# A change to a kernel

A Trainium2 kernel in raw Bass. Each change is traced through the code before it is run; then its result is given, and at the end why.

## The inputs

From the reference program:

~~~python
kernel_name = 'mk_xattn_seq_d4_seqx_r2_4c1af9'
~~~

The reference program's inputs, by name, type and shape:

~~~text
x: float32 [8, 512, 512]
ctx_2048: float32 [8, 512, 1024]
mask_S_fk1: float32 [512]
mask_S_fk0: float32 [512]
L0_xattn_Wq: float32 [512, 1024]
L0_xattn_Wk: float32 [1024, 1024]
L0_xattn_Wv: float32 [1024, 1024]
L0_xattn_Wo: float32 [1024, 512]
L0_xattn_bo: float32 [512]
L0_xattn_token_indices_A: int32 [2]
L0_xattn_token_indices_B: int32 [2]
L1_xattn_wq: float32 [512, 512]
L1_xattn_wk: float32 [1024, 128]
L1_xattn_wv: float32 [1024, 128]
L1_xattn_wo: float32 [512, 512]
L1_xattn_norm_w: float32 [512]
L2_xattn_wq: float32 [512, 512]
L2_xattn_wk: float32 [1024, 128]
L2_xattn_wv: float32 [1024, 128]
L2_xattn_wo: float32 [512, 512]
L2_xattn_norm_w: float32 [512]
L3_xattn_wq: float32 [512, 512]
L3_xattn_wk: float32 [1024, 128]
L3_xattn_wv: float32 [1024, 128]
L3_xattn_wo: float32 [512, 512]
L3_xattn_norm_w: float32 [512]
~~~

## The kernel

This version passes the check below. Parts that the changes do not touch are left out, as marked.

~~~python
from contextlib import ExitStack
import concourse.bass as bass
from concourse import mybir
P = 128
W = 512
F32 = mybir.dt.float32
F32R = mybir.dt.float32r
I32 = mybir.dt.int32
ALU = mybir.AluOpType
ACT = mybir.ActivationFunctionType
AX = mybir.AxisListType
B = 8
C = 512
CT = 1024
S = 512
INNER0 = 1024
INNER = 512
KV = 128
LAYERS = 3
PROJ = INNER0 + LAYERS * KV
KT = S // P
QT = S // P
CK = C // P
EPS = 1e-5
SUPPRESS = 20.0
DMA = 16
SHIFT = 96
BIAS = 64
def as_f32(ap):
    return ap.bitcast(F32)
def project_context(nc, name, ctx_t, weights, scratch, is_k):
    KC = CT // P
    VP = 3
    WB = PROJ // P if is_k else KT * VP
    NCH = KC // 2
    CHUNK_AT = {2 * j + 1: j for j in range(NCH)}
    with ExitStack() as mem:
        def sb(n, shape, dt):
            return mem.enter_context(nc.sbuf_tensor(f"{name}_{n}", shape, dt))
        def sem(n):
            return mem.enter_context(nc.semaphore(f"{name}_{n}"))
# ... lines 42 to 47 left out
        ps = mem.enter_context(nc.psum_tensor(f"{name}_ps", [P, 2, W], F32))
# ... lines 49 to 57 left out
        def chunk_view(j):
            return raw[:, j % 2, 0:2 * S].rearrange("p (k s) -> p k s", k=2)
        def width(n):
            return W if is_k or n % VP < 2 else LAYERS * KV
        def raw_count(b, j):
            return b * (DMA * NCH // 2) + DMA * (KC // 2 + j // 2 + 1)
        block = mem.enter_context(nc.Block())
        @block.gpsimd
        def _(pool):
            for credit in (taken, *stored):
                pool.sem_inc(credit, 1)
        @block.sync
        def _(sp):
            def load(b, place, j):
                sp.wait_ge(lo_done, place * NCH + KC + j - 1)
                src = ctx_t[b].rearrange("(k p) s -> p k s", p=P)
                sp.dma_start(chunk_view(j), src[:, 2 * j:2 * j + 2, :]).then_inc(raw_in[j % 2], DMA)
# ... lines 75 to 80 left out
            with sp.Fori(0, B // 2) as bb:
                for par in range(2):
                    b = bb * 2 + par
                    for n in range(WB):
# ... lines 85 to 91 left out
                        src = out[m % 2][:, :, 0:width(n)]
                        sp.dma_start(dst, as_f32(src) if is_k else src).then_inc(stored[m % 2], DMA)
                        if n in CHUNK_AT:
                            load((b + 1) % B, b + 1, CHUNK_AT[n])
# ... lines 96 to 98 left out
        def _(act):
            def round_chunk(place, par, j):
                act.wait_ge(raw_in[j % 2], raw_count(place, j))
                act.activation(c_hi[par][:, 2 * j:2 * j + 2, :], chunk_view(j), ACT.Copy).then_inc(hi_done, 1)
# ... lines 103 to 107 left out
            with act.Fori(0, B // 2) as bb:
                for par in range(2):
                    b = bb * 2 + par
                    for n in range(WB):
# ... lines 112 to 116 left out
                        if n in CHUNK_AT:
                            round_chunk(b + 1, 1 - par, CHUNK_AT[n])
        @block.vector
        def _(dve):
            def rest_chunk(place, par, j):
                dve.wait_ge(hi_done, place * NCH + KC + j + 1)
                dve.tensor_tensor(c_lo[par][:, 2 * j:2 * j + 2, :], chunk_view(j),
                                  as_f32(c_hi[par][:, 2 * j:2 * j + 2, :]), ALU.subtract).then_inc(lo_done, 1)
            for k in range(KC):
                dve.wait_ge(hi_done, k + 1)
                dve.tensor_tensor(w_lo[:, k, :], raw[:, k % 2, :], as_f32(w_hi[:, k, :]), ALU.subtract)\
                    .then_inc(lo_done, 1)
            for j in range(NCH):
                rest_chunk(0, 0, j)
            with dve.Fori(0, B // 2) as bb:
                for par in range(2):
                    b = bb * 2 + par
                    for n in range(WB):
                        m = par * WB + n
                        if is_k:
                            dve.wait_ge(out_hi, b * WB + n + 1)
                            dve.tensor_tensor(out[m % 2][:, 1, :], ps[:, m % 2, :], as_f32(out[m % 2][:, 0, :]),
                                              ALU.subtract).then_inc(out_lo, 1)
                        if n in CHUNK_AT:
                            rest_chunk(b + 1, 1 - par, CHUNK_AT[n])
        @block.tensor
        def _(pe):
# ... lines 144 to 165 left out
class Kind:
    def __init__(self, layers, inner, head, shared_kv):
        self.layers = layers
        self.d = head
        self.T = inner // P
        self.H = P // head
        self.shared = shared_kv
        self.PASS = 4 * head // P
        self.NS = self.H // 2 * KT
        self.M = self.H * QT
        self.KHEADS = 1 if shared_kv else self.H
        assert self.M == 2 * self.NS and self.T % RING == 0
RING = 4
AHEAD = 3
def attention_layers(nc, name, kind, x_in, x_out, k_scratch, v_scratch, wq, wo, norm_w=None, bias=None):
    L, d, T, H, NS, M, PASS = kind.layers, kind.d, kind.T, kind.H, kind.NS, kind.M, kind.PASS
    N = L * B
    has_norm = norm_w is not None
    scale = d ** -0.5
    UT = T // RING
    PRE = KT - 1 if has_norm else KT
    SUMS = (PRE - 1) * (H // 2)
    LATE = 1 if has_norm else 0
    XAT = (8,) if has_norm else (3, 6)
    OUT_AT = (2, 3, 5, NS - 1) if has_norm else (1, 2, 3)
    PARTS, EARLY = 4, (3 if has_norm else 2)
    SPLIT_AT = T - AHEAD
    XT = CK if has_norm else CK // 2
    XC = CK // XT
    SQ = CK
    MS = 1 + PARTS
    EARLIER = 1 if has_norm else 0
    LOAD_AT = 2 if has_norm else 0
    RS = 4 if kind.shared else 1
    RES = 4 if kind.shared else 2
    UR = CK // RES
    with ExitStack() as mem:
        def sb(n, shape, dt):
            return mem.enter_context(nc.sbuf_tensor(f"{name}_{n}", shape, dt))
        def sem(n):
            return mem.enter_context(nc.semaphore(f"{name}_{n}"))
# ... lines 207 to 217 left out
        a_lo = sb("a_lo", [P, T, S], F32R)
        q_ops = sb("q_ops", [P, RING, H, PASS, S], F32R)
        k_ops = sb("k_ops", [P, RING, kind.KHEADS, PASS, S], F32R)
        v = sb("v", [P, KT, P], F32)
        probs = sb("probs", [P, NS, 2, S], F32)
        sums = sb("sums", [P, H // 2, 2, S], F32) if has_norm else probs[:, 0:H // 2]
        stage = sb("stage", [P, 2, S], F32)
        results = sb("results", [P, RES, S], F32) if has_norm else stage
        max_cols = sb("max_cols", [P, P + QT], F32)
        ident = sb("ident", [P, P], F32)
        ones = sb("ones", [P, P if has_norm else d], F32)
        if has_norm:
            w_raw = sb("w_raw", [P, 1, 4 * W], F32)
            qf = sb("qf", [P, S], F32)
            inv = sb("inv", [P, S], F32)
            sq = sb("sq", [P, CK, S], F32)
            ms = sb("ms", [P, 2, S], F32)
            nw = sb("nw", [P, CK], F32)
        else:
            w_raw = probs[:, 0:4].rearrange("p (a b) c s -> p a (b c s)", a=2)
            bo_cols = sb("bo_cols", [P, C // P], F32)
            spare = probs[:, 0:4].rearrange("p a c s -> p (a c) s")
            hit = spare[0:1, 0:4, :]
            mrow, brow = spare[0:2, 4, :], spare[0:2, 5, :]
            key_no, key_no_i = spare[0:1, 6, :], spare[0:1, 7, :].bitcast(I32)
            b_hi, b_lo = brow.bitcast(F32R), stage[0:2, 0, :].bitcast(F32R)
            ind = [stage[0:1, 1, :].bitcast(F32R), hit[:, 3, :].bitcast(F32R)]
            tok_i = v[0:1, 0, 0:4].bitcast(I32)
            tok, tok_w = v[0:1, 0, 4:8], v[0:1, 0, 8:12]
        ps = mem.enter_context(nc.psum_tensor(f"{name}_ps", [P, 8, W], F32))
        MAXB, OUTB, DENB = (4, 5), 6, 7
        TURNB, QB, SUMB = 4, 5, 5
        OB = (4, 5, 2, 3)
        consts = sem("consts")
        consts_v = sem("consts_v")
        rows_in = sem("rows_in")
        brow_step = sem("brow_step")
        bias_rows = sem("bias_rows")
        rows_set = sem("rows_set")
        w_in = [sem(f"w_in{i}") for i in range(2)]
        nw_in = sem("nw_in")
        w_rounded = sem("w_rounded")
        w_split = sem("w_split")
        x_in_s = sem("x_in")
        x_hi_done = sem("x_hi_done")
# ... lines 263 to 291 left out
        def bank(i):
            return ps[:, i, :]
        def k_head(h):
            return 0 if kind.shared else h
        def rows(p):
            return SHIFT if p == PASS - 1 else P
        def place(it, t):
            return (it + 1, t - T) if t >= T else (it, t)
        def ring_count(it, t):
            return it * UT + t // RING + 1
        WCH = 2 * T * P * CK // (4 * W)
        HALF = WCH // 2
        def chunk(w, c):
            src = w.rearrange("(k p) n -> p k n", p=P)
            n = src.shape[1] // HALF
            return src[:, (c % HALF) * n:(c % HALF + 1) * n, :]
        def raw_chunk(c, slot):
            n = (CK if c < HALF else T) // HALF
            return w_raw[:, slot, :].rearrange("p (k n) -> p k n", k=n), range((c % HALF) * n, (c % HALF + 1) * n)
        block = mem.enter_context(nc.Block())
        X0 = P - d
        @block.sync
        def _(sp):
            def load_k(it, t, n=None):
                s = t % RING
                b, l = (0, 0) if n is None else (n % B, n // B)
                for i, part in enumerate((0, 1, 0)):
                    at = (i * d) % P
                    dst = as_f32(k_ops[at:at + d, s, :, (i * d) // P, :])
                    if kind.shared:
                        src = k_scratch[b, INNER0 // P + l, part][t * d:(t + 1) * d, :]
                        src = src.rearrange("(h p) s -> p h s", h=1)
                    else:
                        src = k_scratch[b, t, part].rearrange("(h p) s -> p h s", h=H)
                    sp.dma_start(dst, src).then_inc(k_in[s], DMA)
            def load_q(it, t):
                s = t % RING
                sp.wait_ge(q_lo, it * T + t + 1)
                for h in range(H):
                    for i, part in enumerate((qn_hi, qn_hi, qn_lo)):
                        at = (i * d) % P
                        sp.dma_start(as_f32(q_ops[at:at + d, s, h, (i * d) // P, :]),
                                     as_f32(part[h * d:(h + 1) * d, :])).then_inc(q_in[s], DMA)
            def load_v(t, n=None):
                b, l = (0, 0) if n is None else (n % B, n // B)
                src = v_scratch[b].rearrange("k p n -> p k n")
                if kind.shared:
                    sp.dma_start(v[:, :, :], src[:, :, bass.ds(INNER0 + l * KV, KV)]).then_inc(v_in, DMA)
                else:
                    sp.dma_start(v[:, :, :], src[:, :, t * P:(t + 1) * P]).then_inc(v_in, DMA)
            def load_x(b, c):
                src = x_in[b].rearrange("(k p) s -> p k s", p=P)[:, c * XT:(c + 1) * XT, :]
                sp.dma_start(x_raw[:, :, :], src).then_inc(x_in_s, DMA)
            load_x(0, 0)
            if has_norm:
                sp.dma_start(nw[:, :], norm_w[0]).then_inc(nw_in, DMA)
                sp.dma_start(w_raw[:, 0, :].rearrange("p (k n) -> p k n", k=CK), chunk(wq[0], 0)).then_inc(w_in[0], DMA)
            else:
                sp.dma_start(bo_cols[:, :], bias["bo"]).then_inc(rows_in, DMA)
                for i, m in enumerate(("mask_a", "mask_b")):
                    sp.dma_start(spare[i:i + 1, 4, :], bias[m].rearrange("(a s) -> a s", a=1)).then_inc(rows_in, DMA)
                for i, m in enumerate(("tok_a", "tok_b")):
                    sp.dma_start(tok_i[:, 2 * i:2 * i + 2], bias[m].rearrange("(a s) -> a s", a=1))\
                        .then_inc(rows_in, DMA)
                sp.wait_ge(bias_rows, 6)
                sp.wait_ge(consts_v, 4)
                def spread(row):
                    n = row.shape[0]
                    return as_f32(row).rearrange("r (a s) -> r a s", a=1).broadcast_to((n, RING * H, S))
                q_rows = as_f32(q_ops[:, :, :, PASS - 1, :]).rearrange("p s h n -> p (s h) n")
                k_rows = as_f32(k_ops[:, :, :, PASS - 1, :]).rearrange("p s h n -> p (s h) n")
                sp.dma_start(q_rows[BIAS:BIAS + 2], spread(b_hi)).then_inc(rows_set, DMA)
                sp.dma_start(q_rows[BIAS + 2:BIAS + 4], spread(b_lo)).then_inc(rows_set, DMA)
                for i in range(4):
                    sp.dma_start(k_rows[BIAS + i:BIAS + i + 1], spread(ind[i % 2])).then_inc(rows_set, DMA)
                sp.wait_ge(rows_set, 6 * DMA)
                for c in range(WCH):
                    if c >= 2:
                        sp.wait_ge(w_split, c - 1)
                    if 2 <= c <= XC:
                        sp.wait_ge(x_split, c - 1)
                        load_x(0, c - 1)
                    dst, ks = raw_chunk(c, c % 2)
                    sp.dma_start(dst, chunk((wq if c < HALF else wo)[0], c)).then_inc(w_in[c % 2], DMA)
            for t in range(AHEAD):
                load_k(0, t)
            load_v(0)
            if has_norm:
                sp.wait_ge(x_split, 1)
                sp.wait_ge(sq_step, 1)
                load_x(1, 0)
                sp.wait_ge(w_split, 1)
                sp.dma_start(w_raw[:, 0, :].rearrange("p (k n) -> p k n", k=T), chunk(wo[0], 1))                    .then_inc(w_in[0], DMA)
            for t in range(AHEAD):
                load_q(0, t)
            with sp.Fori(0, N) as it:
                nxt = (it + 1) % N
                for t in range(T):
                    sp.wait_ge(scored, 1 + (it * T + t) * NS)
                    it_q, t_q = place(it, t + AHEAD)
                    load_k(it_q, t_q, it if t + AHEAD < T else nxt)
                    if t == LOAD_AT:
                        sp.wait_ge(x_split, (it + 1 + EARLIER) * XC)
                        for i in range(RES):
                            sp.wait_ge(stored[i], 1 + it * (UR * DMA))
                        load_x((it + 1 + EARLIER) % B, 0)
                    if t == 0 and has_norm:
                        with sp.If(it % B == B - 1):
                            sp.wait_ge(w_split, 2 * (it // B) + 2)
                            sp.dma_start(w_raw[:, 0, :].rearrange("p (k n) -> p k n", k=CK),
                                         chunk(wq[nxt // B], 0)).then_inc(w_in[0], DMA)
                            sp.dma_start(nw[:, :], norm_w[nxt // B]).then_inc(nw_in, DMA)
                    if t == LOAD_AT and has_norm:
                        with sp.If(it % B == B - 1):
                            sp.wait_ge(w_split, 2 * (it // B) + 3)
                            sp.dma_start(w_raw[:, 0, :].rearrange("p (k n) -> p k n", k=T),
                                         chunk(wo[nxt // B], 1)).then_inc(w_in[0], DMA)
                    if t == SPLIT_AT:
                        for c in range(1, XC):
                            sp.wait_ge(x_split, (it + 1) * XC + c)
                            load_x(nxt % B, c)
                    if t == T - 1:
                        src = x_in[it % B]
                        sp.wait_ge(added, CK + it * CK)
                        if not has_norm:
                            sp.wait_ge(x_split, (it + 2) * XC)
                        for o in range(RS):
                            sp.dma_start(x_res[:, o, :], src[o * P:(o + 1) * P, :]).then_inc(res_in[o], DMA)
                    if not kind.shared:
                        sp.wait_ge(pv, 1 + (it * T + t + 1) * KT)
                        load_v((t + 1) % T, it if t + 1 < T else nxt)
# ... lines 423 to 427 left out
                for o in range(CK):
                    sp.wait_ge(added, CK + it * CK + o + 1)
                    sp.dma_start(x_out[it % B][o * P:(o + 1) * P, :], results[:, o % RES, :])                        .then_inc(stored[o % RES], DMA)
                    if o + RS < CK:
                        sp.dma_start(x_res[:, (o + RS) % RS, :],
                                     x_in[it % B][(o + RS) * P:(o + RS + 1) * P, :])\
                            .then_inc(res_in[(o + RS) % RS], DMA)
                load_q(it + 1, AHEAD - 1)
            for i in range(RES):
                sp.wait_ge(stored[i], 1 + N * UR * DMA)
            sp.wait_ge(x_in_s, (N + 1 + EARLIER) * XC * DMA)
            if has_norm:
                sp.wait_ge(w_in[0], (2 * L + 2) * DMA)
                sp.wait_ge(nw_in, (L + 1) * DMA)
            for t in range(AHEAD):
                sp.wait_ge(k_in[t], ring_count(N, t) * (3 * DMA))
                sp.wait_ge(q_in[t], ring_count(N, t) * (3 * H * DMA))
            sp.wait_ge(v_in, (N + 1 if kind.shared else N * T + 1) * DMA)
        @block.gpsimd
        def _(pool):
            for credit in (scored, pv, normed, *stored):
                pool.sem_inc(credit, 1)
            pool.sem_inc(added, CK)
            pool.memset(ident[:, :], 0.0).then_inc(consts, 1)
            pool.wait_ge(consts, 1)
            pool.affine_select(out=ident[:, :], in_=ident[:, :], compare_op=ALU.not_equal, fill=1.0, base=0,
                               pattern=[[-1, P]], channel_multiplier=1).then_inc(consts, 1)
            if not has_norm:
                pool.iota(key_no_i, pattern=[[1, S]], base=0, channel_multiplier=0).then_inc(consts, 1)
            def sum_squares(n):
                for k in range(1, CK):
                    pool.wait_ge(sq_step, n * SQ + k)
                    pool.tensor_tensor(sq[:, 0, :], sq[:, 0, :], sq[:, k, :], ALU.add).then_inc(sq_step, 1)
            def sum_probs(it, t):
                for i in range(1, PRE):
                    for hp in range(H // 2):
                        n = i * (H // 2) + hp
                        if n == H // 2 and not has_norm:
                            pool.wait_ge(pv, 1 + (it * T + t) * KT + 1)
                        if i > 1:
                            pool.wait_ge(summed, (it * T + t) * SUMS + n - H + 1)
                        pool.wait_ge(exped, (it * T + t) * NS + n + 1)
                        pool.tensor_tensor(sums[:, hp], (probs if i == 1 else sums)[:, hp], probs[:, n], ALU.add)                            .then_inc(summed, 1)
            def rest_q(it, t):
                if has_norm:
                    pool.wait_ge(q_hi, it * T + t + 1)
                    pool.tensor_tensor(qn_lo[:, :], qf[:, :], as_f32(qn_hi[:, :]), ALU.subtract).then_inc(q_lo, 1)
            def rest_output(it, t):
                pool.wait_ge(o_hi, it * T + t + 1)
                pool.tensor_tensor(a_lo[:, t, :], stage[:, t % 2, :], as_f32(a_hi[:, t, :]), ALU.subtract)\
                    .then_inc(o_lo, 1)
            if has_norm:
                sum_squares(0)
            for t in range(AHEAD):
                rest_q(0, t)
            if has_norm:
                sum_squares(1)
            with pool.Fori(0, N) as it:
                for t in range(T):
                    sum_probs(it, t)
# ... lines 488 to 491 left out
                    if has_norm and t == T - 1:
                        sum_squares(it + 2)
                    rest_q(*place(it, t + AHEAD))
        @block.scalar
        def _(act):
            def round_chunk(c, slot, count, l=0):
                act.wait_ge(w_in[slot], count * DMA)
                raw, ks = raw_chunk(c, slot)
                if c < HALF and has_norm:
                    act.wait_ge(nw_in, (l + 1) * DMA)
                for i, k in enumerate(ks):
                    if c < HALF and has_norm:
                        ins = act.activation(wq_hi[:, k, :], raw[:, i, :], ACT.Copy, scale=nw[:, k:k + 1])
                    else:
                        ins = act.activation((wq_hi if c < HALF else wo_hi)[:, k, :], raw[:, i, :], ACT.Copy)
                ins.then_inc(w_rounded, 1)
            def round_x(n, c):
                act.wait_ge(x_in_s, (n * XC + c + 1) * DMA)
                act.activation(x_hi[:, c * XT:(c + 1) * XT, :], x_raw[:, :, :], ACT.Copy).then_inc(x_hi_done, 1)
            def squares(n):
                act.wait_ge(x_in_s, (n + 1) * DMA)
                act.activation(sq[:, :, :], x_raw[:, :, :], ACT.Square).then_inc(sq_step, 1)
            def inv_rms(n):
                act.wait_ge(ms_step, MS * (n + 1))
                act.activation(inv[:, :], ms[:, 1, :], ACT.Sqrt, scale=scale * scale).then_inc(inv_done, 1)
            def round_q(it, t, first=False):
                if has_norm:
                    act.wait_ge(q_taken, it * T + t + 1)
                else:
                    act.wait_ge(q_proj, it * T + t + 1)
                if not first:
                    it_p, t_p = (it, t - 1) if t > 0 else (it - 1, T - 1)
                    act.wait_ge(q_in[t_p % RING], ring_count(it_p, t_p) * (3 * H * DMA))
                if has_norm:
                    act.activation(qn_hi[:, :], qf[:, :], ACT.Copy).then_inc(q_hi, 1)
                else:
                    act.activation(qn_hi[:, :], bank(QB), ACT.Copy, scale=scale).then_inc(q_hi, 1)
            def shift(it, t):
                act.wait_ge(turned, it * T + t + 1)
                for h in range(H):
                    ins = act.activation(q_ops[SHIFT:SHIFT + 1, t % RING, h, PASS - 1, :],
                                         ps[32 * h:32 * h + 1, TURNB, :], ACT.Copy)
                ins.then_inc(shifted, 1)
            def round_output(it, t):
                act.wait_ge(normed, 1 + it * T + t + 1)
                act.activation(a_hi[:, t, :], stage[:, t % 2, :], ACT.Copy).then_inc(o_hi, 1)
            if has_norm:
                round_x(0, 0)
                squares(0)
                round_chunk(0, 0, 1)
                inv_rms(0)
            else:
                for c in range(WCH):
                    round_chunk(c, c % 2, c // 2 + 1)
                    if c < XC:
                        round_x(0, c)
            for t in range(AHEAD - LATE):
                round_q(0, t, first=(t == 0))
            shift(0, 0)
            if has_norm:
                squares(1)
            with act.Fori(0, N) as it:
                for t in range(T):
                    for s in range(NS):
                        act.wait_ge(scored, 1 + (it * T + t) * NS + s + 1)
                        act.activation(probs[:, s], ps[:, 2 * (s % 2):2 * (s % 2) + 2, :], ACT.Exp)\
                            .then_inc(exped, 1)
                        if t == SPLIT_AT and s in ((3,) if has_norm else (1, 3)):
                            round_x(it + 1, 0 if has_norm else s // 2)
                        if has_norm and t == T - 1 and s == NS - 1:
                            squares(it + 2)
                        if has_norm and t == 1 and s == NS - 1:
                            act.wait_ge(q_taken, (it + 1) * T)
                            inv_rms(it + 1)
                        if has_norm and s == 1:
                            round_q(*place(it, t - 1 + AHEAD))
                        if t > 0 and s == NS // 2:
                            round_output(it, t - 1)
                        if has_norm and t == 0 and s == NS // 2:
                            with act.If(it % B == 0):
                                round_chunk(1, 0, 2 * (it // B) + 2)
                        if has_norm and t == SPLIT_AT and s == NS // 2:
                            with act.If(it % B == B - 1):
                                round_chunk(0, 0, 2 * (it // B) + 3, it // B + 1)
                    shift(*place(it, t + 1))
                    if not has_norm:
                        round_q(*place(it, t + AHEAD))
                    if t == T - 1:
                        round_output(it, t)
            if has_norm:
                round_q(N, AHEAD - 1)
        @block.vector
        def _(dve):
            dve.memset(max_cols[:, :], 0.0).then_inc(consts_v, 1)
            dve.memset(ones[:, :], 1.0).then_inc(consts_v, 1)
            dve.memset(as_f32(q_ops[X0:P, :, :, PASS - 1, :]), 0.0).then_inc(consts_v, 1)
            dve.memset(as_f32(k_ops[X0:P, :, :, PASS - 1, :]), 0.0).then_inc(consts_v, 1)
            dve.wait_ge(consts_v, 4)
            dve.memset(as_f32(k_ops[SHIFT:SHIFT + 1, :, :, PASS - 1, :]), 1.0).then_inc(consts_v, 1)
            if not has_norm:
                dve.wait_ge(rows_in, 5 * DMA)
                dve.wait_ge(consts, 3)
                step = [0]
                def then(ins):
                    step[0] += 1
                    ins.then_inc(brow_step, 1)
                    dve.wait_ge(brow_step, step[0])
                then(dve.tensor_scalar(brow, mrow, -1.0, 1.0, ALU.mult, ALU.add))
                then(dve.tensor_scalar(mrow, brow, -SUPPRESS, None, ALU.mult))
                dve.tensor_copy(b_hi, mrow).then_inc(bias_rows, 1)
                dve.wait_ge(bias_rows, 1)
                dve.tensor_tensor(b_lo, mrow, as_f32(b_hi), ALU.subtract).then_inc(bias_rows, 1)
                then(dve.tensor_copy(tok[:, :], tok_i[:, :]))
                then(dve.tensor_scalar(tok_w[:, :], tok[:, :], 0.0, float(S), ALU.is_lt, ALU.mult))
                then(dve.tensor_tensor(tok[:, :], tok[:, :], tok_w[:, :], ALU.add))
                then(dve.tensor_copy(key_no, key_no_i))
                for i in range(4):
                    then(dve.tensor_scalar(hit[:, i, :], key_no, tok[:, i:i + 1], None, ALU.is_equal))
                then(dve.tensor_tensor(hit[:, 0, :], hit[:, 0, :], hit[:, 1, :], ALU.max))
                then(dve.tensor_tensor(hit[:, 2, :], hit[:, 2, :], hit[:, 3, :], ALU.max))
                then(dve.tensor_scalar(hit[:, 1, :], hit[:, 2, :], -1.0, 1.0, ALU.mult, ALU.add))
                dve.tensor_tensor(ind[0], hit[:, 0, :], hit[:, 1, :], ALU.mult).then_inc(bias_rows, 2)
                dve.tensor_copy(ind[1], hit[:, 2, :]).then_inc(bias_rows, 2)
            def rest_chunk(c, slot, count):
                dve.wait_ge(w_rounded, count)
                raw, ks = raw_chunk(c, slot)
                hi, lo = (wq_hi, wq_lo) if c < HALF else (wo_hi, wo_lo)
                for i, k in enumerate(ks):
                    if c < HALF and has_norm:
                        ins = dve.scalar_tensor_tensor(out=lo[:, k, :], in0=raw[:, i, :], scalar=nw[:, k:k + 1],
                                                       in1=as_f32(hi[:, k, :]), op0=ALU.mult, op1=ALU.subtract)
                    else:
                        ins = dve.tensor_tensor(lo[:, k, :], raw[:, i, :], as_f32(hi[:, k, :]), ALU.subtract)
                ins.then_inc(w_split, 1)
            def mean_square(n):
                dve.wait_ge(ssum_done, n + 1)
                dve.tensor_scalar(ms[:, 0, :], bank(SUMB), 1.0 / C, EPS, ALU.mult, ALU.add).then_inc(ms_step, 1)
            def invert_mean_square(n, i):
                w = S // PARTS
                if i == 0:
                    dve.wait_ge(ms_step, MS * n + 1)
                dve.reciprocal(ms[:, 1, i * w:(i + 1) * w], ms[:, 0, i * w:(i + 1) * w]).then_inc(ms_step, 1)
            def take_q(it, t, first=False):
                if has_norm:
                    dve.wait_ge(q_proj, it * T + t + 1)
                    if not first:
                        dve.wait_ge(q_lo, it * T + t)
                    dve.wait_ge(inv_done, it + 1)
                    dve.tensor_tensor(qf[:, :], bank(QB), inv[:, :], ALU.mult).then_inc(q_taken, 1)
                else:
                    dve.wait_ge(q_hi, it * T + t + 1)
                    dve.scalar_tensor_tensor(out=qn_lo[:, :], in0=bank(QB), scalar=scale, in1=as_f32(qn_hi[:, :]),
                                             op0=ALU.mult, op1=ALU.subtract).then_inc(q_lo, 1)
            def reduce_max(it, t, n):
                dve.wait_ge(smax, (it * T + t) * M + n + 1)
                col = n % QT + 32 * (n // QT)
                dve.tensor_reduce(max_cols[:, col:col + 1], bank(MAXB[n % 2]),
                                  AX.X, ALU.max, negate=True).then_inc(reduced, 1)
            def split_x(n, c):
                dve.wait_ge(x_hi_done, n * XC + c + 1)
                dve.tensor_tensor(x_lo[:, c * XT:(c + 1) * XT, :], x_raw[:, :, :],
                                  as_f32(x_hi[:, c * XT:(c + 1) * XT, :]), ALU.subtract).then_inc(x_split, 1)
            def reciprocals(it, t, parts):
                n = S // PARTS
                for i in parts:
                    if i == 0:
                        dve.wait_ge(den_done, it * T + t + 1)
                        if not has_norm and t < 2:
                            dve.wait_ge(stored[t], 1 + it * (2 * DMA))
                        if t >= 2:
                            dve.wait_ge(o_lo, it * T + t - 1)
                    dve.reciprocal(stage[:, t % 2, i * n:(i + 1) * n], bank(DENB)[:, i * n:(i + 1) * n])                        .then_inc(recip_done, 1)
            def normalise(it, t):
                dve.wait_ge(recip_done, (it * T + t + 1) * PARTS)
                dve.tensor_tensor(stage[:, t % 2, :], bank(OUTB), stage[:, t % 2, :], ALU.mult).then_inc(normed, 1)
            if has_norm:
                split_x(0, 0)
                rest_chunk(0, 0, 1)
                mean_square(0)
                for i in range(PARTS):
                    invert_mean_square(0, i)
            else:
                for c in range(WCH):
                    rest_chunk(c, c % 2, c + 1)
                    if c < XC:
                        split_x(0, c)
            for t in range(AHEAD):
                take_q(0, t, first=(t == 0))
            for n in range(M):
                reduce_max(0, 0, n)
            with dve.Fori(0, N) as it:
                for t in range(T):
                    for n in range(M):
                        reduce_max(*place(it, t + 1), n)
                        if has_norm and t == 0 and n == NS:
                            mean_square(it + 1)
                        if has_norm and t == 0 and NS < n <= NS + PARTS:
                            invert_mean_square(it + 1, n - NS - 1)
                        if t > 0 and n == 0:
                            if not has_norm:
                                reciprocals(it, t - 1, range(PARTS - 1, PARTS))
                            else:
                                normalise(it, t - 1)
                        if t > 0 and n == 1 and not has_norm:
                            normalise(it, t - 1)
                        if t == SPLIT_AT and n in XAT:
                            split_x(it + 1, XAT.index(n))
                        if has_norm and t == 0 and n == M // 2:
                            with dve.If(it % B == 0):
                                rest_chunk(1, 0, 2 * (it // B) + 2)
                        if has_norm and t == SPLIT_AT and n == M // 2 + 2:
                            with dve.If(it % B == B - 1):
                                rest_chunk(0, 0, 2 * (it // B) + 3)
                    reciprocals(it, t, range(EARLY))
                    take_q(*place(it, t + AHEAD))
                    if t < T - 1:
                        reciprocals(it, t, range(EARLY, PARTS - 1 + LATE))
# ... lines 709 to 723 left out
        def _(pe):
            bank_q = q_taken if has_norm else q_lo
            def sum_squares(n):
                pe.wait_ge(sq_step, (n + 1) * SQ)
                pe.matmul(bank(SUMB), ones[:, :], sq[:, 0, :], start=True, stop=True).then_inc(ssum_done, 1)
            def project_q(it, t, tiles=range(CK), first=False):
                if t == 0 and 0 in tiles:
                    pe.wait_ge(x_split, (it + 1) * XC)
                if t == 0 and 0 in tiles and has_norm:
                    pe.wait_ge(ms_step, MS * it + 1)
                    if not first:
                        pe.wait_ge(w_split, 2 * (it // B) + 1)
                for k in tiles:
                    for i, (w, x) in enumerate(((wq_hi, x_hi), (wq_hi, x_lo), (wq_lo, x_hi))):
                        last = pe.matmul(bank(QB), w[:, k, t * P:(t + 1) * P], x[:, k, :],
                                         start=(k == 0 and i == 0), stop=(k == CK - 1 and i == 2))
                if CK - 1 in tiles:
                    last.then_inc(q_proj, 1)
            def maxima(it, t, n):
                s = t % RING
                if n == 0:
                    pe.wait_ge(k_in[s], ring_count(it, t) * (3 * DMA))
                    pe.wait_ge(q_in[s], ring_count(it, t) * (3 * H * DMA))
                elif n >= 2:
                    pe.wait_ge(reduced, (it * T + t) * M + n - 1)
                h, q = n // QT, n % QT
                for p in range(PASS):
                    last = pe.matmul(bank(MAXB[n % 2]), q_ops[0:rows(p), s, h, p, q * P:(q + 1) * P],
                                     k_ops[0:rows(p), s, k_head(h), p, :], start=(p == 0), stop=(p == PASS - 1))
                last.then_inc(smax, 1)
            def turn(it, t):
                pe.wait_ge(reduced, (it * T + t + 1) * M)
                for q in range(QT):
                    last = pe.transpose(ps[:, TURNB, q * P:(q + 1) * P], max_cols[:, q:q + P], ident[:, :])
                last.then_inc(turned, 1)
            def scores(it, t, n):
                s, kt, hp = t % RING, n // (H // 2), n % (H // 2)
                if n == 0:
                    pe.wait_ge(shifted, it * T + t + 1)
                if n >= 2:
                    pe.wait_ge(exped, (it * T + t) * NS + n - 1)
                for j in range(2):
                    h = 2 * hp + j
                    for p in range(PASS):
                        last = pe.matmul(bank(2 * (n % 2) + j), k_ops[:, s, k_head(h), p, kt * P:(kt + 1) * P],
                                         q_ops[:, s, h, p, :], start=(p == 0), stop=(p == PASS - 1))
                last.then_inc(scored, 1)
            def outputs(it, t, kt):
# ... lines 772 to 784 left out
                last.then_inc(pv, 1)
            def denominators(it, t):
                pe.wait_ge(summed, (it * T + t + 1) * SUMS)
                for kt in (0, *range(PRE, KT)):
                    for h in range(H):
                        last = pe.matmul(ps[h * d:(h + 1) * d, DENB, :], ones[:, 0:d],
                                         probs[:, kt * (H // 2) + h // 2, h % 2, :] if kt else sums[:, h // 2, h % 2, :],
                                         start=(kt == 0), stop=(kt == 0 if PRE == KT else kt == KT - 1),
                                         skip_group_check=True)
                last.then_inc(den_done, 1)
            def project_out(o, tiles):
                for t in tiles:
                    for i, (w, a) in enumerate(((wo_hi, a_hi), (wo_hi, a_lo), (wo_lo, a_hi))):
                        last = pe.matmul(bank(OB[o]), w[:, t, o * P:(o + 1) * P], a[:, t, :],
                                         start=(t == 0 and i == 0), stop=(t == T - 1 and i == 2))
                if T - 1 in tiles:
                    last.then_inc(o_proj, 1)
            pe.wait_ge(consts, 2)
            pe.wait_ge(consts_v, 5)
            if has_norm:
                sum_squares(0)
                pe.wait_ge(w_split, 1)
            else:
                pe.wait_ge(w_split, WCH)
                pe.wait_ge(rows_set, 6 * DMA)
            for t in range(AHEAD):
                if t > 0:
                    pe.wait_ge(bank_q, t)
                project_q(0, t, first=(t == 0))
            for n in range(M):
                if n == 1:
                    pe.wait_ge(bank_q, AHEAD)
                maxima(0, 0, n)
            turn(0, 0)
            with pe.Fori(0, N) as it:
                for t in range(T):
                    for n in range(H // 2):
                        if t == 0 and n == 1:
                            pe.wait_ge(added, CK + it * CK)
                        scores(it, t, n)
                    if t == 0 and H == 2:
                        pe.wait_ge(added, CK + it * CK - 2)
                    for r in range(NS):
# ... lines 828 to 834 left out
                        if t == 0 and r == 0 and H == 2:
                            pe.wait_ge(added, CK + it * CK)
                        if H // 2 + r < NS and not (r == 0 and has_norm):
                            scores(it, t, H // 2 + r)
                        if r == 0:
                            pe.wait_ge(bank_q, it * T + t + AHEAD)
                        if not summing:
                            maxima(*place(it, t + 1), 2 * r + 1)
                        if r == 0 and has_norm:
                            scores(it, t, H // 2)
                        if r in OUT_AT and not (r == NS - 1 and has_norm):
                            outputs(it, t, OUT_AT.index(r))
                        if summing:
                            pe.wait_ge(ms_step, MS * (it + 1) + 1)
                            maxima(*place(it, t + 1), 2 * r + 1)
                    if not has_norm:
                        outputs(it, t, KT - 1)
                    else:
                        denominators(it, t)
                    turn(*place(it, t + 1))
                    if has_norm:
                        project_q(*place(it, t + AHEAD))
                    else:
                        project_q(*place(it, t + AHEAD), tiles=range(CK // 2))
                        denominators(it, t)
                        project_q(*place(it, t + AHEAD), tiles=range(CK // 2, CK))
                if has_norm:
                    pe.wait_ge(w_split, 2 * (it // B) + 2)
                pe.wait_ge(o_lo, (it + 1) * T - 1)
                pe.wait_ge(shifted, (it + 1) * T + 1)
                project_out(0, range(T - 1))
                pe.wait_ge(bank_q, (it + 1) * T + AHEAD)
                project_out(1, range(T - 1))
                pe.wait_ge(o_lo, (it + 1) * T)
                project_out(0, [T - 1])
                project_out(1, [T - 1])
                pe.wait_ge(exped, (it + 1) * (T * NS))
                for o in range(2, CK):
                    project_out(o, range(T))
def build(nc, a, out):
    k_scratch = nc.dram_tensor("k_scratch", (B, PROJ // P, 2, P, S), F32, kind="Internal").ap()
    v_scratch = nc.dram_tensor("v_scratch", (B, KT, P, PROJ), F32, kind="Internal").ap()
    project_context(nc, "kp", a["ctx_t"], a["wk"], k_scratch, True)
    project_context(nc, "vp", a["ctx_t"], a["wv"], v_scratch, False)
    bias = dict(bo=a["bo"], mask_a=a["mask_a"], mask_b=a["mask_b"], tok_a=a["tok_a"], tok_b=a["tok_b"])
    attention_layers(nc, "a0", Kind(1, INNER0, 64, False), a["x_t"], out, k_scratch, v_scratch,
                     a["wq0"], a["wo0"], bias=bias)
    attention_layers(nc, "a1", Kind(LAYERS, INNER, 32, True), out, out, k_scratch, v_scratch,
                     a["wq"], a["wo"], norm_w=a["norm_w"])
def kernel(**inputs):
    import numpy as np
# ... lines 886 to 888 left out
    arrays = {
# ... lines 890 to 894 left out
        "wo0": inputs["L0_xattn_Wo"][None],
        "wq": np.stack([inputs[f"L{i}_xattn_wq"] for i in own]),
        "wo": np.stack([inputs[f"L{i}_xattn_wo"] for i in own]),
        "norm_w": np.stack([inputs[f"L{i}_xattn_norm_w"].reshape(CK, P).T for i in own]),
# ... lines 899 to 906 left out
    aps = {n: nc.dram_tensor(f"in_{n}", x.shape, mybir.dt.from_np(x.dtype), kind="ExternalInput").ap()
           for n, x in arrays.items()}
    out = nc.dram_tensor("out_t", (B, C, S), F32, kind="ExternalOutput").ap()
# ... lines 910 to 913 left out
~~~

## The check

Each version is built for the chip and then run in the instruction-level simulator with its race detector on. The run must end, and the outputs must be finite and agree with the reference within bounds. A version can fail by a data race, a semaphore race, a deadlock, NaN or inf, wrong values, a read of memory that it has not written, or a refusal by the build. The simulator fills memory that was never written with NaN and refuses most reads of bytes that still belong to an earlier tile. The race detector takes semaphore waits and drains, with what follows from them, as order. Queue order serves between TensorE's matmuls and transposes, except in the row-tile case below; on another engine it does not order a compute instruction's write after an earlier compute instruction's read, whatever the distance. It also counts as data races, when nothing orders them, two engines on one PSUM bank and 32-partition quadrant, reads included; two matmuls from different row tiles of one tiling mode into one bank and quadrant; and two Pool instructions in which different Q7 cores both read or both write the same 16 partitions, the cores being counted from each operand's start partition. A wait on an engine's compute instruction covers its earlier compute instructions. Most reads of SBUF or PSUM bytes last written under another tensor's name are refused, padding included.

## Change 1, to the kernel above

~~~diff
--- before.py
+++ after.py
@@ -241,7 +241,7 @@
             mrow, brow = spare[0:2, 4, :], spare[0:2, 5, :]
             key_no, key_no_i = spare[0:1, 6, :], spare[0:1, 7, :].bitcast(I32)
             b_hi, b_lo = brow.bitcast(F32R), stage[0:2, 0, :].bitcast(F32R)
-            ind = [stage[0:1, 1, :].bitcast(F32R), hit[:, 3, :].bitcast(F32R)]
+            ind = [stage[0:1, 1, :].bitcast(F32R), key_no.bitcast(F32R)]
             tok_i = v[0:1, 0, 0:4].bitcast(I32)
             tok, tok_w = v[0:1, 0, 4:8], v[0:1, 0, 8:12]
         ps = mem.enter_context(nc.psum_tensor(f"{name}_ps", [P, 8, W], F32))
@@ -353,8 +353,12 @@
                 for i, m in enumerate(("tok_a", "tok_b")):
                     sp.dma_start(tok_i[:, 2 * i:2 * i + 2], bias[m].rearrange("(a s) -> a s", a=1))\
                         .then_inc(rows_in, DMA)
+                for t in range(AHEAD):
+                    load_k(0, t)
                 sp.wait_ge(bias_rows, 6)
                 sp.wait_ge(consts_v, 4)
+                sp.wait_ge(consts, 4)
+                sp.dma_start(raw_chunk(0, 0)[0], chunk(wq[0], 0)).then_inc(w_in[0], DMA)
                 def spread(row):
                     n = row.shape[0]
                     return as_f32(row).rearrange("r (a s) -> r a s", a=1).broadcast_to((n, RING * H, S))
@@ -365,7 +369,7 @@
                 for i in range(4):
                     sp.dma_start(k_rows[BIAS + i:BIAS + i + 1], spread(ind[i % 2])).then_inc(rows_set, DMA)
                 sp.wait_ge(rows_set, 6 * DMA)
-                for c in range(WCH):
+                for c in range(1, WCH):
                     if c >= 2:
                         sp.wait_ge(w_split, c - 1)
                     if 2 <= c <= XC:
@@ -373,8 +377,9 @@
                         load_x(0, c - 1)
                     dst, ks = raw_chunk(c, c % 2)
                     sp.dma_start(dst, chunk((wq if c < HALF else wo)[0], c)).then_inc(w_in[c % 2], DMA)
-            for t in range(AHEAD):
-                load_k(0, t)
+            if has_norm:
+                for t in range(AHEAD):
+                    load_k(0, t)
             load_v(0)
             if has_norm:
                 sp.wait_ge(x_split, 1)
@@ -454,6 +459,8 @@
                                pattern=[[-1, P]], channel_multiplier=1).then_inc(consts, 1)
             if not has_norm:
                 pool.iota(key_no_i, pattern=[[1, S]], base=0, channel_multiplier=0).then_inc(consts, 1)
+                pool.wait_ge(consts, 3)
+                pool.memset(as_f32(k_ops[X0:SHIFT, :, :, PASS - 1, :]), 0.0).then_inc(consts, 1)
             def sum_squares(n):
                 for k in range(1, CK):
                     pool.wait_ge(sq_step, n * SQ + k)
@@ -541,12 +548,16 @@
                 round_chunk(0, 0, 1)
                 inv_rms(0)
             else:
-                for c in range(WCH):
+                for c in range(HALF):
                     round_chunk(c, c % 2, c // 2 + 1)
                     if c < XC:
                         round_x(0, c)
             for t in range(AHEAD - LATE):
                 round_q(0, t, first=(t == 0))
+                if not has_norm and HALF + t < WCH:
+                    round_chunk(HALF + t, (HALF + t) % 2, (HALF + t) // 2 + 1)
+            if not has_norm:
+                act.wait_ge(w_split, WCH)
             shift(0, 0)
             if has_norm:
                 squares(1)
@@ -585,12 +596,10 @@
             dve.memset(max_cols[:, :], 0.0).then_inc(consts_v, 1)
             dve.memset(ones[:, :], 1.0).then_inc(consts_v, 1)
             dve.memset(as_f32(q_ops[X0:P, :, :, PASS - 1, :]), 0.0).then_inc(consts_v, 1)
-            dve.memset(as_f32(k_ops[X0:P, :, :, PASS - 1, :]), 0.0).then_inc(consts_v, 1)
-            dve.wait_ge(consts_v, 4)
-            dve.memset(as_f32(k_ops[SHIFT:SHIFT + 1, :, :, PASS - 1, :]), 1.0).then_inc(consts_v, 1)
+            dve.memset(as_f32(k_ops[SHIFT:P, :, :, PASS - 1, :]), 1.0).then_inc(consts_v, 1)
             if not has_norm:
                 dve.wait_ge(rows_in, 5 * DMA)
-                dve.wait_ge(consts, 3)
+                dve.wait_ge(consts, 4)
                 step = [0]
                 def then(ins):
                     step[0] += 1
@@ -671,12 +680,14 @@
                 for i in range(PARTS):
                     invert_mean_square(0, i)
             else:
-                for c in range(WCH):
+                for c in range(HALF):
                     rest_chunk(c, c % 2, c + 1)
                     if c < XC:
                         split_x(0, c)
             for t in range(AHEAD):
                 take_q(0, t, first=(t == 0))
+                if not has_norm and HALF + t < WCH:
+                    rest_chunk(HALF + t, (HALF + t) % 2, HALF + t + 1)
             for n in range(M):
                 reduce_max(0, 0, n)
             with dve.Fori(0, N) as it:
@@ -800,12 +811,12 @@
                 if T - 1 in tiles:
                     last.then_inc(o_proj, 1)
             pe.wait_ge(consts, 2)
-            pe.wait_ge(consts_v, 5)
+            pe.wait_ge(consts_v, 4)
             if has_norm:
                 sum_squares(0)
                 pe.wait_ge(w_split, 1)
             else:
-                pe.wait_ge(w_split, WCH)
+                pe.wait_ge(w_split, HALF)
                 pe.wait_ge(rows_set, 6 * DMA)
             for t in range(AHEAD):
                 if t > 0:
@@ -858,8 +869,7 @@
                         project_q(*place(it, t + AHEAD), tiles=range(CK // 2))
                         denominators(it, t)
                         project_q(*place(it, t + AHEAD), tiles=range(CK // 2, CK))
-                if has_norm:
-                    pe.wait_ge(w_split, 2 * (it // B) + 2)
+                pe.wait_ge(w_split, WCH * (it // B + 1))
                 pe.wait_ge(o_lo, (it + 1) * T - 1)
                 pe.wait_ge(shifted, (it + 1) * T + 1)
                 project_out(0, range(T - 1))
~~~

### Trace

1. The hunks, in order.
- `ind[1]` moves from `hit[:, 3, :]` (spare row 3) to `key_no` (spare row 6).
- SP, a0 only: `load_k(0, t)` for three t is issued before the bias waits. `sp.wait_ge(consts, 4)` is added. Chunk 0's load moves ahead of the bias-row spreads.
- SP: the chunk loop starts at 1.
- SP: the later `load_k` prologue becomes norm-only.
- Pool, a0 only: a wait on `consts` 3, then a memset of `k_ops[X0:SHIFT]`, last pass, raising `consts` to 4.
- ACT: the wo chunks are rounded between `round_q` calls, then `act.wait_ge(w_split, WCH)`.
- DVE: one `k_ops[SHIFT:P]` memset to 1.0 replaces the zero memset, the wait on `consts_v` 4 and the row memset. `consts` is waited to 4.
- DVE: the wo rests move between `take_q` calls.
- PE: `consts_v` 4 and `w_split` HALF at the start; `w_split` `WCH * (it // B + 1)` before `project_out`.

2. Constants. For a0: d=64, T=8, H=2, PASS=2, NS=4, M=8, X0=64, XT=2, XC=2, WCH = 2·8·128·4/2048 = 4, HALF=2, N=8. For a1: d=32, T=4, H=4, PASS=1, X0=96, WCH=2, HALF=1.

3. Does chunk 0 overwrite a row still needed? `w_raw = probs[:, 0:4].rearrange(...)` with a=2 makes slot 0 spare rows 0 to 3 and slot 1 rows 4 to 7. The spread sources are `b_hi` (row 5), `b_lo` and `ind[0]` (stage), and `ind[1]` (now row 6). None is in slot 0. The `hit` rows 0 to 3 are read by the DVE chain, whose last readers are the two `ind` instructions. `bias_rows` reaches 6 only as 1+1+2+2, so SP's wait covers both, and with them every earlier `then`. Chunk 0 is safe. Chunk 1 goes to slot 1 after `sp.wait_ge(rows_set, 6 * DMA)`, when all six spreads have landed; the Trainium skill (DMA page) says the full count means the data has landed.

4. Is row 6 free when `ind[1]` is written? Its readers are the four `is_equal` instructions, each followed by a wait on `brow_step`. Three more waited steps follow. `hit[:, 2, :]` was produced by a waited step. The tensor is still `probs` and one partition is written, the same one the spread reads. This is closed.

5. k_ops contents in a0. `load_k` with i=0 and 1 fills pass 0, partitions 0–63 and 64–127; i=2 fills pass 1, partitions 0–63. Pass 1 then has 64–95 zeroed by Pool, 64–67 replaced by the spreads, and 96–127 set to one by DVE. No two early writers meet unordered: the spreads wait for `consts` 4 and `consts_v` 4, and the early `load_k` bytes are disjoint from both memsets. The q spreads also follow the q memset through `consts_v` 4.

6. Do ones in rows 97–127 change scores? `scores` contracts all 128 rows. The q memset zeroes `q_ops[X0:P]`, and `shift` writes only row 96. Rows 97–127 therefore give 1·0 = 0, and row 96 stays one. `maxima` stops at SHIFT in the last pass. In a1 rows 96–127 are exactly X0 to P, and `load_k`/`load_q` write 0–95, so the values hold there too.

7. Does PE see Pool's zeros? PE waits `consts` only to 2. It also waits `rows_set` to 96, and those DMAs are issued after SP's `consts` 4. The chain Pool → SP → DMA → PE orders the memset before `maxima`.

8. Do the Pool cores collide? The k_ops memset starts at partition 64, so cores counted from there are core 0 for 64–79 and core 1 for 80–95. The `ident` instructions wrote those partitions with cores 4 and 5. `pool.wait_ge(consts, 3)` stands between, and covers memset, affine_select and iota. The next 128-partition Pool instruction is `sum_probs`, which waits on `exped`; that follows ACT, `scored`, PE, `rows_set` and SP's `consts` 4. This is closed. Both memsets have three free dimensions, in SBUF, with starts at 64 and 96.

9. What did DVE's removed wait order? `max_cols` is zeroed and then written by `reduce_max`. The latter waits on `smax`, and PE waits `consts_v` 4 first. `ones` is read by PE only after that wait. `ms`, `stage` and the rest are untouched by the memsets. There are exactly four `consts_v` increments, so no waiter is left at 5.

10. The chunk pipeline in a0, by hand.
- SP: chunk 0; chunk 1; c=2 waits `w_split` 1 and `x_split` 1, issues `load_x(0, 1)` and chunk 2 to slot 0; c=3 waits `w_split` 2 and issues chunk 3 to slot 1; then `load_v`, and `load_q(0, 0)` waiting `q_lo` 1.
- ACT: chunk 0 (`w_in[0]` 16), x 0, chunk 1 (`w_in[1]` 16), x 1 (`x_in_s` 32), `round_q(0, 0)`, chunk 2 (`w_in[0]` 32), `round_q(0, 1)` (`q_in[0]` 96), chunk 3 (`w_in[1]` 32), `round_q(0, 2)`, `w_split` 4.
- DVE: rest 0, split 0, rest 1, split 1, `take_q(0, 0)`, rest 2 (`w_rounded` 3), `take_q(0, 1)`, rest 3 (`w_rounded` 4), `take_q(0, 2)`.
- PE: `w_split` 2, `x_split` 2, project 0; `q_lo` 1, project 1; `q_lo` 2, project 2.

Could these circle? SP's last chunk needs only `w_split` 2, which precedes any q work. `round_q(0, 1)` needs `load_q(0, 0)`, which needs `take_q(0, 0)`, already ahead of rest 2. No cycle exists. Each slot has one load in flight per semaphore, since `w_split` separates them.

11. Is raw data in `probs` overwritten early? Chunks 2 and 3 now live there while PE starts. The first Exp into `probs` comes after `act.wait_ge(w_split, WCH)` = 4, so DVE's reads are done, and ACT's own reads too, since `w_split` follows `w_rounded`. Pool's writes to `probs[:, 0]` follow `exped`. This WAR is closed by a semaphore rather than by queue order.

12. When does PE read wo? Only in `project_out`, after `w_split` 4·(it//8+1) = 4 for it 0 to 7. wq's two chunks are covered by HALF = 2. In a1, 2·(it//B+1) equals the old `2 * (it // B) + 2`. DVE never waits for `project_out` before rest 3, so it can be reached.

13. The early `load_k` reads `k_scratch`, written in an earlier block; the end of `project_context`'s SP code is left out and unchanged. `k_in` counts are unchanged: one triple per t in either kernel kind. `load_v` overwrites the `tok` bytes in `v`, after SP's `bias_rows` 6. The allocations at lines 207 to 217 are left out; no tensor is added.

14. Weighing. No fault was found. The riskiest new access is the load of wo chunks into `probs` space while attention is starting, and `act.wait_ge(w_split, WCH)` closes it; the next is chunk 0 landing over `hit`, closed by `bias_rows` 6 and the move of `ind[1]` to row 6. The forecast is a pass.

Verdict before the run: it passes the check (chance of passing: 92 in 100).

### Result

The version passed the check.

## Why change 1 passed

A near version failed with a data race:

~~~text
RaceCondition: Serialization hazard (Pool instruction with Q7 core 4 writing SBUF partitions 64-79 then Pool instruction with Q7 core 0 writing SBUF partitions 64-79): the earlier instruction is Pool instruction #7 and engine Pool is only synchronized with Pool instructions through #5 when the current instruction issues; two Q7 cores both reading, or both writing, the same 16 SBUF partitions at the same time can corrupt data and hang the Pool engine (seen on trn2 hardware). Make the Pool engine wait for the earlier instruction's completion before it issues the current one.
Earlier instruction:
[cut]
~~~

From that version to this one:

~~~diff
--- before.py
+++ after.py
@@ -459,6 +459,7 @@
                                pattern=[[-1, P]], channel_multiplier=1).then_inc(consts, 1)
             if not has_norm:
+                pool.iota(key_no_i, pattern=[[1, S]], base=0, channel_multiplier=0).then_inc(consts, 1)
+                pool.wait_ge(consts, 3)
                 pool.memset(as_f32(k_ops[X0:SHIFT, :, :, PASS - 1, :]), 0.0).then_inc(consts, 1)
-                pool.iota(key_no_i, pattern=[[1, S]], base=0, channel_multiplier=0).then_inc(consts, 1)
             def sum_squares(n):
                 for k in range(1, CK):
~~~

The place most easily broken is the new Pool instruction `pool.memset(as_f32(k_ops[X0:SHIFT, :, :, PASS - 1, :]), 0.0)`. With X0 = 64 and SHIFT = 96 it starts at partition 64, so core 0 writes 64–79 and core 1 writes 80–95. `affine_select` on `ident` starts at partition 0, so its cores 4 and 5 write those same partitions. The addresses differ; the clash is two cores on one 16-partition group.

The line that keeps it right is `pool.wait_ge(consts, 3)`. The `ident` memset, `affine_select` and `iota` raise `consts` by one each, so 3 means all three have completed. `iota` writes partition 0 only, with core 0, as `affine_select` does there.

The near version lacks the wait and puts `iota` after the memset. Its only Pool wait there is `pool.wait_ge(consts, 1)`, which covers the first memset. The message names core 4, then core 0, on 64–79, with Pool synchronized only through #5 and the earlier instruction #7. The instructions are cut, but of the Pool instructions here only the `k_ops` memset starts at partition 64, and the wait already covers the `ident` memset, so the pair is `affine_select` and the `k_ops` memset.

The deciding rule comes from the message and the stated check; the Trainium skill's GPSIMD page adds that consecutive Pool instructions are no barrier between cores. The simulator pass settles nothing about the chip (chip: not run).

The trace in hindsight. The forecast was right. Step 8 decided it: it counted cores from partition 64, set them against cores 4 and 5 of the `ident` instructions, and closed the hazard with `pool.wait_ge(consts, 3)`. The near version's failure confirms that a wait covering `affine_select` is needed there. Step 14 ranked the chunk loads into `probs` as riskiest, whereas the near run shows the Pool pair failing; the passing version does not have that fault. Step 13 rested in part on the left-out end of `project_context`, for the order of `k_scratch` before the early `load_k`; the pass settles that order as far as the race detector sees.

To carry over. When a Pool instruction with a nonzero start partition is added behind one starting at 0, count the Q7 cores from each operand's start and, where different cores both read or both write the same 16 partitions, check that a semaphore wait or an explicit drain covers the earlier instruction, even if the tensors are different.
